# A change to a kernel

A Trainium2 kernel in raw Bass. Each change is traced through the code before it is run; then its result is given, and at the end why.

## The inputs

From the reference program:

~~~python
kernel_name = 'mk_flamingo_gated_d1_seqx_r4_2a2c68'
~~~

The reference program's inputs, by name, type and shape:

~~~text
x: float32 [4, 1024, 256]
ctx_1024: float32 [4, 77, 256]
g_xattn: float32 [1]
g_ffn: float32 [1]
L0_xattn_W_q: float32 [256, 256]
L0_xattn_b_q: float32 [256]
L0_xattn_W_k: float32 [256, 256]
L0_xattn_b_k: float32 [256]
L0_xattn_W_v: float32 [256, 256]
L0_xattn_b_v: float32 [256]
L0_xattn_W_o: float32 [256, 256]
L0_xattn_b_o: float32 [256]
L0_ffn_ln_g: float32 [256]
L0_ffn_ln_b: float32 [256]
L0_ffn_Wr: float32 [256, 7]
L0_ffn_W1: float32 [7, 256, 1024]
L0_ffn_W3: float32 [7, 256, 1024]
L0_ffn_W2: float32 [7, 1024, 256]
L0_ffn_W1s: float32 [256, 1024]
L0_ffn_W3s: float32 [256, 1024]
L0_ffn_W2s: float32 [1024, 256]
~~~

## The kernel

This version passes the check below. Parts that the changes do not touch are left out, as marked.

~~~python
from contextlib import ExitStack
import concourse.bass as bass
import concourse.mybir as mybir
F32 = mybir.dt.float32
F32R = mybir.dt.float32r
I32 = mybir.dt.int32
U32 = mybir.dt.uint32
ALU = mybir.AluOpType
ACT = mybir.ActivationFunctionType
AX = mybir.AxisListType
P = 128
B, S, D = 4, 1024, 256
SK = 77
H, DH = 16, 16
FF = 1024
E = 7
CAP = 732
EPS = 1e-5
T = B * S
N = 512
TT = N // P
NB = T // N
KD = D // P
NF = FF // P
# ... lines 25 to 28 left out
HALF = CAP // 2
# ... lines 30 to 34 left out
RING = 4
# ... lines 36 to 89 left out
def period(do, b):
# ... lines 91 to 136 left out
    if not b.at(NB - 2):
# ... lines 138 to 140 left out
def last_period(do, b):
# ... lines 142 to 174 left out
    for k in range(NF):
# ... lines 176 to 188 left out
    down(NF - 2, b)
    down(NF - 1, b)
    do("shared_out", b)
def token_blocks(eng, steps):
# ... lines 193 to 195 left out
    start, end = Turn(0, 0), Turn(NB // 2 - 1, 1)
    first_period(do, start)
    period(do, start.next())
    with eng.Fori(1, NB // 2 - 1) as i:
        period(do, Turn(i, 0))
        period(do, Turn(i, 1))
    period(do, Turn(NB // 2 - 1, 0))
# ... lines 203 to 228 left out
class Steps:
    def __init__(self, eng, sem, base):
        self.eng, self.sem, self.base, self.k = eng, sem, base, 0
# ... lines 232 to 234 left out
    def wait(self):
        self.eng.wait_ge(self.sem, self.base + self.k)
def build(nc, a, out):
# ... lines 238 to 262 left out
    gT = ar(114, 2, RING, N)
# ... lines 264 to 285 left out
    sil = [af(40, N), af(42, N)]
    xn = af(44, TT, D)
    gf = sb("hidden", [P, 2, N])
# ... lines 289 to 294 left out
    sh_stage = [af(32, WCOLS // 2), af(40, WCOLS // 2), gf.rearrange("p a n -> p (a n)")]
# ... lines 296 to 325 left out
    bank = [ctx.enter_context(nc.psum_tensor(f"bank{j}", [P, 512], F32)) for j in range(8)]
# ... lines 327 to 357 left out
    a_ready b_ready sil_done gmul_done gh_ready gl_ready acc_ready acc_done out_stored0 out_stored1
# ... lines 359 to 361 left out
    sig = {n: sem(n) for n in names}
# ... lines 363 to 380 left out
        before = 32 if buf == 0 else 0
# ... lines 382 to 388 left out
    def _(sp):
# ... lines 390 to 434 left out
        def load_keys(b):
            if b.c == 0:
# ... lines 437 to 446 left out
                for base, part in ((0, 0), (32, 0), (64, 1)):
                    for w in range(2):
                        sp.dma_start(kst[base + 16 * w:base + 16 * w + 16, :, w, :].bitcast(F32), ks[part, w, :, :, bt, :])\
                          .then_inc(sig["kst_loaded"], 16)
        def stack_queries(b):
# ... lines 452 to 454 left out
            for r in range(4):
                for base in (0, 64):
                    sp.dma_start(qst[base:base + 32, r::4, :].bitcast(F32), q_of(b)[32 * r:32 * r + 32, 0].bitcast(F32)).then_inc(sig["qst_loaded"], 16)
# ... lines 458 to 465 left out
        def store_z(b):
            sp.wait_ge(sig["z_ready"], (b.n + 1) * TT)
            sp.dma_start(z_rows[b.n], zb).then_inc(sig["z_stored"], 16)
            if not (b.at(NB - 2) or b.at(NB - 1)):
                sp.dma_start(xb[b.c], x_rows[b.n + 2]).then_inc(x_loaded[b.c], 16)
        def store_out(b):
            if b.at(NB - 1):
# ... lines 473 to 484 left out
        def first_weights(b):
            store_z(b)
            if b.at(NB - 1):
# ... lines 488 to 492 left out
        for c in range(2):
            sp.wait_ge(out_stored[c], 16 * NB // 2 + 16 * c)
        sp.wait_ge(sig["scattered"], 16 * NR * E)
    @block.gpsimd
    def _(pool):
# ... lines 498 to 503 left out
        pool.affine_select(out=ident[:, :], in_=ident[:, :], compare_op=ALU.not_equal, fill=1.0, base=0,
# ... lines 505 to 508 left out
        do(pool.affine_select(out=kneg, in_=kneg.bitcast(F32), compare_op=ALU.not_equal, fill=-1.0, base=0,
# ... lines 510 to 513 left out
        do(pool.affine_select(out=lower[:, :], in_=mones[:, :], compare_op=ALU.is_gt, fill=0.0, base=0,
# ... lines 515 to 531 left out
        def split_shared():
            for n in range(NPIECE):
                m, col, h = n // NSTEP0, n % NSTEP0 * PIECE, n // 2
                pool.wait_ge(sig["wsplit_hi"], NSTEP0 + n + 1)
                pool.tensor_tensor(W0[:, 1, m, col:col + PIECE], sh_stage[h % 3][:, n % 2 * PIECE:(n % 2 + 1) * PIECE],
                                   W0[:, 0, m, col:col + PIECE].bitcast(F32), ALU.subtract).then_inc(sig["wsplit_lo"], 1)
        def attention_lo(b, half):
# ... lines 539 to 542 left out
            for k in range(KD):
                pool.wait_ge(sig["ah_ready"], b.n * KD + k + 1)
                aT = q_of(b)
                pool.tensor_tensor(aT[:, 1, k], att[:, k], aT[:, 0, k].bitcast(F32), ALU.subtract)\
# ... lines 547 to 566 left out
        def route_const(ch):
            if ch > 0:
                return
            pool.wait_ge(sig["lg_done"], NB)
            pool.wait_ge(sig["z_stored"], 16 * NB)
            pool.iota(r_em8, pattern=[[0, NTT], [1, E]], base=-8, channel_multiplier=0,
                      allow_small_or_imprecise_dtypes=True).then_inc(sig["r_const"], 1)
            pool.iota(r_tok, pattern=[[P, NTT]], base=1, channel_multiplier=1,
                      allow_small_or_imprecise_dtypes=True).then_inc(sig["r_const"], 1)
            pool.iota(r_iota, pattern=[[1, P]], base=0, channel_multiplier=0,
                      allow_small_or_imprecise_dtypes=True).then_inc(sig["r_const"], 1)
            pool.iota(r_steps, pattern=[[RT, NR]], base=RT, channel_multiplier=0,
                      allow_small_or_imprecise_dtypes=True).then_inc(sig["r_const"], 1)
            pool.memset(r_ones, 1.0).then_inc(sig["r_const"], 1)
            for n in range(NPIECE):
# ... lines 582 to 584 left out
                pool.tensor_tensor(W1_[:, 1, m, cols], stage[matrix(Turn(0, 0), m)[0]][:, cols],
                                   W1_[:, 0, m, cols].bitcast(F32), ALU.subtract).then_inc(sig["wsplit_lo"], 1)
# ... lines 587 to 608 left out
        for c in range(2):
            pool.wait_ge(out_stored[c], 16 * NB // 2 + 16 * c)
# ... lines 611 to 624 left out
    @block.scalar
    def _(act):
        def split_attention(j):
            act.copy(wat[:, 0, j], watt_stage[:, j]).then_inc(sig["wsplit_hi"], 1)
        def project_keys():
            act.wait_ge(sig["ctx_loaded"], 16 * KD)
            act.copy(ctx_s[:, 0], ctx_f.rearrange("p k b t -> p k (b t)")).then_inc(sig["ctx_hi"], 1)
            act.wait_ge(sig["wk_loaded"], 16)
            split_attention(1)
            act.wait_ge(sig["wq_loaded"], 16)
            split_attention(0)
            act.wait_ge(sig["bk_loaded"], 16)
            for k in range(KD):
                act.wait_ge(sig["kps_ready"], k + 1)
                act.activation(k_s[:, 0, k], bank[k][:, 0:B * SK], ACT.Identity, bias=bk[:, k:k + 1])\
                   .then_inc(sig["k_hi"], 1)
            act.wait_ge(sig["consts_loaded"], 16 * NCONST)
            act.activation(tgx[:, :], gx[:, :], ACT.Tanh).then_inc(sig["tanh_done"], 1)
            act.activation(tgf[:, :], gy[:, :], ACT.Tanh).then_inc(sig["tanh_done"], 1)
        def project_values():
            act.wait_ge(stage_loaded[0], 32)
            for j in (2, 3):
                split_attention(j)
            act.copy(wrs[:, :, 0:E], wrf[:, :, :]).then_inc(sig["wr_hi"], 1)
        def split_shared(h):
            act.wait_ge(shared_loaded[h % 3], 16 * (h // 3 + 1))
            for j in range(2):
                m, col = h // 2, (h % 2 * 2 + j) * PIECE
                act.copy(W0[:, 0, m, col:col + PIECE], sh_stage[h % 3][:, j * PIECE:(j + 1) * PIECE])\
                   .then_inc(sig["wsplit_hi"], 1)
        def transpose_x(b):
            for k in range(KD):
                act.wait_ge(sig["xT_ready"], b.n * KD + k + 1)
                act.copy(xT[:, 0, k], bank[6 + k][:, :]).then_inc(sig["xh_ready"], 1)
        def queries(b):
            for k in range(KD):
                act.wait_ge(sig["q_ready"], b.n * KD + k + 1)
                act.activation(q_of(b)[:, 0, k], bank[4 + k][:, :], ACT.Identity, bias=bq[:, k:k + 1])\
                   .then_inc(sig["qh_ready"], 1)
        def maxima_T(b):
            act.wait_ge(sig["mT_ready"], b.n + 1)
            if b.at(1):
                act.wait_ge(sig["qst_loaded"], 16 * NQST)
                act.wait_ge(sig["qst_rest_loaded"], 16)
            act.copy(mtr[:, :], bank[maxT_bank(b)][0:H, :]).then_inc(sig["mtr_ready"], 1)
        def exps(b, p):
            act.wait_ge(sig["scores_ready"], b.n * NPAIR + p + 1)
            if p >= 2:
                act.wait_ge(sig["pv_done"], b.n * NPAIR + p - 1)
            for w in range(2):
                last = act.activation(prob[p % 2][0:SK, w], bank[2 * (p % 2) + w][0:SK, :], ACT.Exp, scale=DH ** -0.5)
            last.then_inc(sig["exp_done"], 1)
        def first_scores(b):
            for p in range(2):
                exps(b, p)
        def scores(b, half):
            for p in range(2 + 2 * half, 4 + 4 * half):
                exps(b, p)
                if b.at(0):
                    split_shared(p - 2)
            if half == 0:
                return
            act.wait_ge(sig["attn_done"], b.n * NG + 2)
            act.copy(q_of(b)[:, 0, 0], att[:, 0]).then_inc(sig["ah_ready"], 1)
        def attention_hi(b):
            act.wait_ge(sig["attn_done"], (b.n + 1) * NG)
            act.copy(q_of(b)[:, 0, 1], att[:, 1]).then_inc(sig["ah_ready"], 1)
        def transpose_z(b):
            for k in range(KD):
                act.wait_ge(sig["zT_ready"], b.n * KD + k + 1)
                act.activation(hTs[b.c][:, 0, k], bank[z_bank(b) + k][:, :], ACT.Identity, bias=lnb[:, k:k + 1],
                               scale=lng[:, k:k + 1]).then_inc(sig["hh_ready"], 1)
        def logits(b):
            act.wait_ge(sig["lg_ready"], b.n + 1)
            act.copy(lgs[:, :], bank[6 if b.at(0) else 5][0:2 * E, :]).then_inc(sig["lgs_ready"], 1)
        def hidden_hi(b, f):
# ... lines 701 to 712 stand in the diff
            m, j = n // 4, n % 4
            buf, loaded = matrix(e, m)
            if j == 0:
                act.wait_ge(stage_loaded[buf], loaded)
            dst = (W1_ if e.c == 0 else W0)[:, 0, m, j * PIECE:(j + 1) * PIECE]
            act.copy(dst, stage[buf][:, j * PIECE:(j + 1) * PIECE]).then_inc(sig["wsplit_hi"], 1)
        def xe_hi(e, g):
            k, half = g % KD, g // KD
            ps = bank[XE_BANK[g] if e.at(0) else 7]
            act.wait_ge(sig["xeT_ready"], e.n * 4 + g + 1)
            act.activation(xe[e.c][:, 0, k, half * HALF:(half + 1) * HALF], ps[:, 0:HALF], ACT.Identity,
                           bias=lnb[:, k:k + 1], scale=lng[:, k:k + 1]).then_inc(sig["xe_hi"], 1)
        def first_pieces(k):
            for n in range(3 * k, 3 * k + 3):
                split_piece(Turn(0, 0), n)
        def choose(ch):
            first_pieces(ch)
        def count():
            act.wait_ge(sig["r_onehots"], 1)
            act.activation(r_e2, r_d, ACT.Exp).then_inc(sig["rexp_done"], 1)
            first_pieces(2)
        def place(k, part):
            if k == 1 and part == 0:
                first_pieces(3)
        def store_last(b):
            if b.at(NB - 1):
                act.wait_ge(sig["acc_done"], NB * TT)
                act.dma_start(out_rows[b.n], x1[b.c]).then_inc(out_stored[b.c], 16)
        def first_tokens():
            for g in range(4):
                xe_hi(Turn(0, 0), g)
        token_blocks(act, {"project_keys": project_keys, "project_values": project_values,
                           "first_scores": first_scores, "scores": scores, "attention_hi": attention_hi,
                           "transpose_x": transpose_x, "queries": queries, "maxima_T": maxima_T,
                           "transpose_z": transpose_z, "logits": logits, "up": up, "last_hidden": last_hidden,
                           "choose": choose, "count": count, "place": place,
                           "first_tokens": first_tokens, "shared_out": store_last})
# ... lines 750 to 764 stand in the diff
                    xe_hi(e.next(), XT_AT.index(n))
        with_experts(act, expert)
    @block.vector
    def _(dve):
        def split_attention(n, j):
            dve.wait_ge(sig["wsplit_hi"], n + 1)
            dve.tensor_tensor(wat[:, 1, j], watt_stage[:, j], wat[:, 0, j].bitcast(F32), ALU.subtract)\
               .then_inc(sig["wsplit_lo"], 1)
        def project_keys():
            dve.wait_ge(sig["ctx_hi"], 1)
            dve.tensor_tensor(ctx_s[:, 1], ctx_f.rearrange("p k b t -> p k (b t)"), ctx_s[:, 0].bitcast(F32),
                              ALU.subtract).then_inc(sig["ctx_lo"], 1)
            split_attention(0, 1)
            split_attention(1, 0)
        def keys_lo():
            for k in range(KD):
                dve.wait_ge(sig["k_hi"], k + 1)
                dve.scalar_tensor_tensor(out=k_s[:, 1, k], in0=bank[k][:, 0:B * SK], scalar=bk[:, k:k + 1],
                                         in1=k_s[:, 0, k].bitcast(F32), op0=ALU.add, op1=ALU.subtract)\
                   .then_inc(sig["k_lo"], 1)
            dve.wait_ge(sig["tanh_done"], 2)
            dve.tensor_scalar(tbo[:, :], tbo[:, :], tgx[:, 0:1], None, ALU.mult).then_inc(sig["tbo_ready"], 1)
        def project_values():
            split_attention(2, 2)
            split_attention(3, 3)
            dve.wait_ge(sig["wr_hi"], 1)
            dve.tensor_tensor(wrs[:, :, E:2 * E], wrf[:, :, :], wrs[:, :, 0:E].bitcast(F32), ALU.subtract)\
               .then_inc(sig["wr_ready"], 1)
            for b in range(B):
                dve.wait_ge(sig["vps_ready"], b + 1)
                dve.tensor_tensor(vall[0:SK, b], bank[2 + b % 2][0:SK, 0:D], bvb[:, :], ALU.add)\
                   .then_inc(sig["v_ready"], 1)
        def norm_stats(st, which, src, ready):
            for t in range(TT):
                st.did(dve.bn_stats(stt[which][:, t], src[:, t]))
            st.wait()
            apart(dve)
            for t in range(TT):
                last = dve.bn_aggr(mv[which][:, t], stt[which][:, t])
                if t < TT - 1:
                    st.did(last)
            last.then_inc(ready, 1)
        def norm(b):
            st = Steps(dve, sig["dve_s1"], b.n * 7)
            dve.wait_ge(x_loaded[b.c], (b.i + 1) * 16)
            dve.wait_ge(sig["xn_ready"], b.n * TT)
            norm_stats(st, 0, xb[b.c], sig["mv_ready"])
            assert st.k == 7
            dve.wait_ge(sig["rstd_ready"], b.n + 1)
            dve.wait_ge(sig["mv_ready"], b.n + 1)
            st.wait()
            for t in range(TT):
                dve.tensor_scalar(xn[:, t], xb[b.c][:, t], mv[0][:, t, 0:1], rstd[0][:, t:t + 1], ALU.subtract, ALU.mult)\
                   .then_inc(sig["xn_ready"], 1)
        def transpose_x(b):
            for k in range(KD):
                dve.wait_ge(sig["xh_ready"], b.n * KD + k + 1)
                dve.tensor_tensor(xT[:, 1, k], bank[6 + k][:, :], xT[:, 0, k].bitcast(F32), ALU.subtract)\
                   .then_inc(sig["xl_ready"], 1)
        def queries(b):
            for k in range(KD):
                dve.wait_ge(sig["qh_ready"], b.n * KD + k + 1)
                dve.scalar_tensor_tensor(out=q_of(b)[:, 1, k], in0=bank[4 + k][:, :], scalar=bq[:, k:k + 1],
                                         in1=q_of(b)[:, 0, k].bitcast(F32), op0=ALU.add, op1=ALU.subtract)\
                   .then_inc(sig["ql_ready"], 1)
        def maxima(b, t):
            dve.wait_ge(sig["m_ready"], b.n * TT + t + 1)
            for j, (h0, h1) in enumerate(MAX_HEADS):
                last = dve.tensor_reduce(mx[:, t, h0:h1],
                                         bank[max_banks(b, t)[j]][:, 0:(h1 - h0) * SK].rearrange("p (h t) -> p h t", t=SK), AX.X, ALU.max)
            last.then_inc(sig["m_done"], 1)
        def scores(b, half):
            dve.wait_ge(sig["z_stored"], b.n * 16)
            for g in range(2 * half, 2 * half + 2):
                dve.wait_ge(sig["pv_done"], b.n * NPAIR + 2 * g + 2)
                dve.wait_ge(sig["hl_ready"], b.n * KD)
                dve.wait_ge(sig["attn_done"], b.n * NG + g)
                va, dn = (slice(0, 64), slice(64, 128)) if g % 2 == 0 else (slice(64, 128), slice(0, 64))
                dve.reciprocal(rc[va, :], bank[4 + g % 2][dn, :]).then_inc(sig["recip_done"], 1)
                dve.wait_ge(sig["recip_done"], b.n * NG + g + 1)
                dve.tensor_tensor(att[va, g // 2], bank[4 + g % 2][va, :], rc[va, :], ALU.mult)\
                   .then_inc(sig["attn_done"], 1)
        def project(b):
            st = Steps(dve, sig["dve_s2"], b.n * 7)
            dve.wait_ge(sig["xb_ready"], (b.n + 1) * TT)
            dve.wait_ge(out_stored[b.c], b.i * 16 + 16 * b.c)
            for t in range(TT):
                dve.wait_ge(sig["oproj_ready"], b.n * TT + t + 1)
                dve.scalar_tensor_tensor(out=x1[b.c][:, t], in0=bank[project_bank(b, t)][:, 0:D], scalar=tgx[:, 0:1],
                                         in1=xb[b.c][:, t], op0=ALU.mult, op1=ALU.add).then_inc(sig["x1_ready"], 1)
            dve.wait_ge(sig["x1_ready"], (b.n + 1) * TT)
            dve.wait_ge(sig["z_ready"], b.n * TT)
            norm_stats(st, 1, x1[b.c], sig["mv2_ready"])
            assert st.k == 7
        def norm2(b):
            dve.wait_ge(sig["rstd2_ready"], b.n + 1)
            dve.wait_ge(sig["mv2_ready"], b.n + 1)
            dve.wait_ge(sig["dve_s2"], (b.n + 1) * 7)
            for t in range(TT):
                dve.tensor_scalar(zb[:, t], x1[b.c][:, t], mv[1][:, t, 0:1], rstd[1][:, t:t + 1], ALU.subtract, ALU.mult)\
                   .then_inc(sig["z_ready"], 1)
        def transpose_z(b):
            for k in range(KD):
                dve.wait_ge(sig["hl_ready"], b.n * KD + k)
                dve.wait_ge(sig["hh_ready"], b.n * KD + k + 1)
                dve.tensor_scalar(hf[:, :], bank[z_bank(b) + k][:, :], lng[:, k:k + 1], lnb[:, k:k + 1], ALU.mult, ALU.add)\
                   .then_inc(sig["hf_ready"], 1)
                dve.wait_ge(sig["hf_ready"], b.n * KD + k + 1)
                dve.tensor_tensor(hTs[b.c][:, 1, k], hf[:, :], hTs[b.c][:, 0, k].bitcast(F32), ALU.subtract)\
                   .then_inc(sig["hl_ready"], 1)
        def logits_T(b):
            dve.wait_ge(sig["lgT_ready"], b.n + 1)
            dve.tensor_copy(lgall[:, bass.ds(b.n * TT, TT), :],
                            bank[7 if b.at(0) else 3][:, 0:64].rearrange("p (t e) -> p t e", t=TT)[:, :, 0:2 * E]).then_inc(sig["lg_done"], 1)
        def hidden_lo(b, f):
            dve.wait_ge(sig["gh_ready"], b.n * NF + f + 1)
# ... lines 881 to 894 stand in the diff
            for t in range(TT):
                dve.wait_ge(sig["acc_ready"], b.n * TT + t // 2 * 2 + 2)
                dve.scalar_tensor_tensor(out=x1[b.c][:, t], in0=bank[6 + t // 2][:, t % 2 * D:t % 2 * D + D],
                                         scalar=tgf[:, 0:1], in1=x1[b.c][:, t], op0=ALU.mult, op1=ALU.add)\
                   .then_inc(sig["acc_done"], 1)
        rst = Steps(dve, sig["route_step"], 0)
        def do(ins):
            rst.did(ins)
            rst.wait()
        def choose(ch):
            fl = lambda v: v.rearrange("p t e -> p (t e)")
            bc = lambda v: v.unsqueeze(2).broadcast_to([P, NTT, E])
            if ch == 0:
                dve.wait_ge(sig["lg_done"], NB)
                dve.wait_ge(sig["r_const"], 5)
                do(dve.tensor_tensor(r_lg, lgall[:, :, 0:E], lgall[:, :, E:2 * E], ALU.add))
            else:
                do(dve.scalar_tensor_tensor(out=fl(r_lg), in0=fl(r_oh[:, 0]), scalar=-3e38, in1=fl(r_lg),
                                            op0=ALU.mult, op1=ALU.add))
            do(dve.tensor_reduce(r_m[:, ch], r_lg, AX.X, ALU.max))
            do(dve.tensor_tensor(r_tmp, r_lg, bc(r_m[:, ch]), ALU.is_equal))
            do(dve.tensor_tensor(r_tmp, r_tmp, r_em8, ALU.mult))
            do(dve.tensor_reduce(r_i[:, ch], r_tmp, AX.X, ALU.min))
            do(dve.tensor_tensor(r_oh[:, ch], r_em8, bc(r_i[:, ch]), ALU.is_equal))
            if ch == 1:
                dve.tensor_tensor(r_d, r_m[:, 1], r_m[:, 0], ALU.subtract).then_inc(sig["r_onehots"], 1)
        def count():
            dve.wait_ge(sig["rexp_done"], 1)
            do(dve.tensor_scalar(r_d, r_e2, 1.0, None, ALU.add))
            do(dve.reciprocal(r_g[:, 0], r_d))
            do(dve.tensor_scalar(r_g[:, 0], r_g[:, 0], tgf[:, 0:1], None, ALU.mult))
            do(dve.tensor_tensor(r_g[:, 1], r_g[:, 0], r_e2, ALU.mult))
            dve.wait_ge(sig["r_counts"], 2)
            do(dve.tensor_copy(r_tot, bank[4][:, 0:2 * NTT * E].rearrange("p (t e) -> p t e", e=E)))
            for e in range(E):
                rst.did(dve.tensor_tensor_scan(r_inc[:, :, e], r_ones, r_tot[:, :, e], 0.0, ALU.mult, ALU.add))
            rst.wait()
            do(dve.tensor_tensor(r_inc, r_inc, r_tot, ALU.subtract))
            do(dve.tensor_tensor(r_inc, bank[3][:, 0:2 * NTT * E].rearrange("p (t e) -> p t e", e=E), r_inc, ALU.add))
            do(dve.tensor_tensor(r_inc, r_inc, r_oh.rearrange("p c t e -> p (c t) e"), ALU.mult))
            do(dve.tensor_reduce(r_pos, r_inc, AX.X, ALU.add))
        def onehot_columns(m):
            n = m * OHV
            if n >= 2 * OHV:
                dve.wait_ge(sig["oh_used"], n - OHV)
            dve.tensor_tensor(r_val[m % 2][:, :, 1], r_iota[:, 0:NSL].unsqueeze(1).broadcast_to([P, OHV, NSL]),
                              r_hi[:, n:n + OHV].unsqueeze(2).broadcast_to([P, OHV, NSL]), ALU.is_equal)\
               .then_inc(sig["oh_column"], 1)
        def slots():
            reached = r_inc.rearrange("p t e -> p (t e)")[:, 0:2 * NTT * NR].rearrange("p (t k) -> p t k", k=NR)
            do(dve.tensor_tensor(reached, r_pos.unsqueeze(2).broadcast_to([P, 2 * NTT, NR]),
                                 r_steps.unsqueeze(1).broadcast_to([P, 2 * NTT, NR]), ALU.is_ge))
            do(dve.tensor_reduce(r_ge, reached, AX.X, ALU.add))
            do(dve.tensor_scalar(r_hi, r_i.rearrange("p c t -> p (c t)"), float(NR), 8.0 * NR, ALU.mult, ALU.add))
            do(dve.tensor_tensor(r_hi, r_hi, r_ge, ALU.add))
            do(dve.scalar_tensor_tensor(out=r_lo, in0=r_ge, scalar=-float(RT), in1=r_pos, op0=ALU.mult, op1=ALU.add))
            do(dve.tensor_scalar(r_ge, r_pos, float(CAP), None, ALU.is_ge))
            last = dve.scalar_tensor_tensor(out=r_lo, in0=r_ge, scalar=1e6, in1=r_lo, op0=ALU.mult, op1=ALU.add)
            last.then_inc(sig["slots_ready"], 1)
            dve.wait_ge(sig["slots_ready"], 1)
            onehot_columns(0)
            onehot_columns(1)
        def onehot_rows(first, last):
            for n in range(first, last):
                if n >= OHV and n % OHV == OHB and n + OHB < 2 * NTT:
                    onehot_columns(n // OHV + 1)
                if n >= OHB:
                    dve.wait_ge(sig["oh_used"], n - OHB + 1)
                dve.tensor_scalar(r_row[:, n % OHB], r_iota[:, 0:RT], r_lo[:, n:n + 1], None, ALU.is_equal)\
                   .then_inc(sig["oh_row"], 1)
        def place(k, part):
            onehot_rows(*placed(k, part))
        def table():
            dve.wait_ge(sig["oh_used"], 2 * NTT)
            tk = r_val[0][:, 0, 0]
            do(dve.tensor_copy(tabw[0:RT, :], bank[5][0:RT, NSL:2 * NSL]))
            do(dve.tensor_scalar(tk[0:RT], bank[5][0:RT, 0:NSL], -1.0, None, ALU.add))
            do(dve.tensor_scalar(tabg[0:RT, :], tk[0:RT], 0.0, None, ALU.max))
            do(dve.tensor_scalar(r_val[0][0:RT, 0, 1], tk[0:RT], 0.0, 2.0 * T, ALU.is_lt, ALU.mult))
            dve.tensor_tensor(tabs[0:RT, :], tk[0:RT], r_val[0][0:RT, 0, 1], ALU.add).then_inc(sig["tab_done"], 1)
            dve.wait_ge(sig["tab_done"], 1)
            dve.tensor_copy(gidx[0:RT, :], tabg[0:RT, 0:NR]).then_inc(sig["gather_idx"], 1)
        def xe_lo(e, g):
            k, half = g % KD, g // KD
            cols = slice(half * HALF, (half + 1) * HALF)
            ps = bank[XE_BANK[g] if e.at(0) else 7]
            dve.wait_ge(sig["xe_lo"], e.n * 4 + g)
            dve.wait_ge(sig["xe_hi"], e.n * 4 + g + 1)
            dve.tensor_scalar(hf[:, 0:HALF], ps[:, 0:HALF], lng[:, k:k + 1], lnb[:, k:k + 1], ALU.mult, ALU.add)\
               .then_inc(sig["xe_f"], 1)
            dve.wait_ge(sig["xe_f"], e.n * 4 + g + 1)
            dve.tensor_tensor(xe[e.c][:, 1, k, cols], hf[:, 0:HALF], xe[e.c][:, 0, k, cols].bitcast(F32), ALU.subtract)\
               .then_inc(sig["xe_lo"], 1)
        def first_tokens():
            for g in range(4):
                xe_lo(Turn(0, 0), g)
        token_blocks(dve, {"project_keys": project_keys, "keys_lo": keys_lo, "project_values": project_values, "norm": norm, "scores": scores, "transpose_x": transpose_x, "project": project,
                           "queries": queries, "norm2": norm2, "transpose_z": transpose_z, "logits_T": logits_T,
                           "maxima": maxima, "up": up, "last_hidden": last_hidden, "shared_out": shared_out,
                           "choose": choose, "count": count,
                           "slots": slots, "place": place, "table": table, "first_tokens": first_tokens})
        def index_now(e):
            dve.tensor_copy(sidx[e.c][0:RT, :], tabs[0:RT, bass.ds(e.n * NR, NR)]).then_inc(sig["sidx_ready"], 1)
            dve.tensor_copy(gw[e.c][0:RT, :], tabw[0:RT, bass.ds(e.n * NR, NR)]).then_inc(sig["gw_ready"], 1)
        def split_piece(e, n):
            m, j = n // 4, n % 4
            buf, _ = matrix(e, m)
            dve.wait_ge(sig["wsplit_hi"], e.n * NPIECE + 4 * NSTEP0 + n + 1)
            w = W1_ if e.c == 0 else W0
            cols = slice(j * PIECE, (j + 1) * PIECE)
            dve.tensor_tensor(w[:, 1, m, cols], stage[buf][:, cols], w[:, 0, m, cols].bitcast(F32), ALU.subtract)\
               .then_inc(sig["wsplit_lo"], 1)
        def y_out(e, half):
            if half == 0:
                dve.wait_ge(sig["gw_ready"], e.n + 1)
                dve.wait_ge(sig["ye_free"], e.n + 1)
            for t in range(NR // 2):
                dve.wait_ge(sig["acc_ready"], T // P + (e.n * 2 + half) * (NR // 2) + t + 1)
                r = half * (NR // 2) + t
                dve.tensor_scalar(ye[0:RT, r, :], bank[4 + t][0:RT, 0:D], gw[e.c][0:RT, r:r + 1], None, ALU.mult)\
                   .then_inc(sig["acc_done"], 1)
        def expert(e):
            base = NB * NF + e.n * 2 * NF
            dve.wait_ge(sig["acc_done"], T // P + e.n * NR)
            index_now(e)
            if not e.at(E - 1):
# ... lines 1021 to 1037 stand in the diff
                    xe_lo(e.next(), XT_AT.index(n))
                if n == NF + 1:
                    y_out(e, 0)
            y_out(e, 1)
        with_experts(dve, expert)
    @block.tensor
    def _(pe):
        def three(o, lhs, rhs, first, last):
            pe.matmul(o, lhs[0], rhs[0], start=first, stop=False)
            pe.matmul(o, lhs[0], rhs[1], start=False, stop=False)
            return pe.matmul(o, lhs[1], rhs[0], start=False, stop=last)
        def project_keys():
            pe.wait_ge(sig["ctx_lo"], 1)
            pe.wait_ge(sig["wsplit_lo"], 1)
            for m in range(KD):
                for k in range(KD):
                    last = three(bank[m][:, 0:B * SK], [wat[:, j, 1, k, m * P:(m + 1) * P] for j in range(2)],
                                 [ctx_s[:, j, k] for j in range(2)], k == 0, k == KD - 1)
                last.then_inc(sig["kps_ready"], 1)
        def project_values():
            pe.wait_ge(sig["wsplit_lo"], NSTEP0 - 1)
            for b in range(B):
                if b >= 2:
                    pe.wait_ge(sig["v_ready"], b - 1)
                for k in range(KD):
                    last = three(bank[2 + b % 2][0:SK, 0:D], [ctx_s[:, j, k, b * SK:(b + 1) * SK] for j in range(2)],
                                 [wat[:, j, 2, k] for j in range(2)], k == 0, k == KD - 1)
                last.then_inc(sig["vps_ready"], 1)
        def transpose_x(b):
            if b.at(0):
                pe.wait_ge(sig["ident_ready"], 1)
            if b.at(2):
                pe.wait_ge(sig["lg_done"], 1)
            for k in range(KD):
                for t in range(TT):
                    if k == 0:
                        pe.wait_ge(sig["xn_ready"], b.n * TT + t + 1)
                    mm = pe.transpose(bank[6 + k][:, t * P:(t + 1) * P], xn[:, t, k * P:(k + 1) * P], ident[:, :])
                mm.then_inc(sig["xT_ready"], 1)
        def queries(b):
            pe.wait_ge(sig["xl_ready"], (b.n + 1) * KD)
            if b.at(0):
                pe.wait_ge(sig["wsplit_lo"], 2)
            elif b.at(1):
                pe.wait_ge(sig["m_done"], TT)
            else:
                pe.wait_ge(sig["x1_ready"], b.n * TT - 1)
            for m in range(KD):
                for k in range(KD):
                    mm = three(bank[4 + m][:, :], [wat[:, j, 0, k, m * P:(m + 1) * P] for j in range(2)],
                               [xT[:, j, k] for j in range(2)], k == 0, k == KD - 1)
                mm.then_inc(sig["q_ready"], 1)
        def maxima(b, t):
            if b.at(0):
                if t == 0:
                    pe.wait_ge(sig["v_ready"], B)
                    pe.wait_ge(sig["k_lo"], KD)
                    pe.wait_ge(sig["ql_ready"], KD)
                    pe.wait_ge(sig["kbd_loaded"], 128)
                elif t >= 2:
                    pe.wait_ge(sig["m_done"], t - 1)
            elif b.at(1):
                pe.wait_ge(sig["m_done"], TT + max(t - 1, 0))
                if t == 0:
                    pe.wait_ge(sig["ql_ready"], 2 * KD)
            else:
                pe.wait_ge(sig["m_done"], b.n * TT + t)
                if t == 0:
                    pe.wait_ge(sig["x1_ready"], b.n * TT)
                    pe.wait_ge(sig["ql_ready"], (b.n + 1) * KD)
                    if b.c == 0:
                        pe.wait_ge(sig["kbd_loaded"], (b.i + 1) * 128)
                if t == 1:
                    pe.wait_ge(sig["lg_done"], b.n)
            for j, (h0, h1) in enumerate(MAX_HEADS):
                for k in range(KD):
# ... lines 1114 to 1142 left out
        def first_scores(b):
# ... lines 1144 to 1149 left out
            else:
                pe.wait_ge(sig["gmul_done"], (b.n - 1) * NF)
# ... lines 1152 to 1168 left out
                    pe.wait_ge(sig["x1_ready"], b.n * TT + t - banks + 1)
                for k in range(KD):
                    mm = three(bank[project_bank(b, t)][:, 0:D], [q_of(b)[:, j, k, t * P:(t + 1) * P] for j in range(2)],
                               [wat[:, j, 3, k] for j in range(2)], k == 0, k == KD - 1)
                mm.then_inc(sig["oproj_ready"], 1)
        def transpose_z(b):
            if b.at(0):
                pe.wait_ge(sig["m_done"], 2 * TT)
            elif not b.at(NB - 1):
                pe.wait_ge(sig["m_done"], (b.n + 1) * TT + 1)
            for k in range(KD):
                for t in range(TT):
                    if k == 0:
                        pe.wait_ge(sig["z_ready"], b.n * TT + t + 1)
                    mm = pe.transpose(bank[z_bank(b) + k][:, t * P:(t + 1) * P], zb[:, t, k * P:(k + 1) * P], ident[:, :])
                mm.then_inc(sig["zT_ready"], 1)
        def logits(b):
            if b.at(0):
                pe.wait_ge(sig["wr_ready"], 1)
            pe.wait_ge(sig["hl_ready"], (b.n + 1) * KD)
            for k in range(KD):
                for j in range(2):
                    mm = pe.matmul(bank[6 if b.at(0) else 5][0:2 * E, :], wrs[:, k, :], hTs[b.c][:, j, k], start=(k + j == 0),
                                   stop=(k + j == 2))
            mm.then_inc(sig["lg_ready"], 1)
        def logits_T(b):
            pe.wait_ge(sig["lgs_ready"], b.n + 1)
            apart(pe)
            for t in range(TT):
                mm = pe.transpose(bank[7 if b.at(0) else 3][:, 16 * t:16 * t + 2 * E], lgs[:, t * P:(t + 1) * P], ident[0:2 * E, 0:2 * E])
            mm.then_inc(sig["lgT_ready"], 1)
        def up(b, f):
            if b.at(0) and f == 0:
                pe.wait_ge(sig["wsplit_lo"], 4 * NSTEP0)
            for w, ready in ((0, sig["a_ready"]), (1, sig["b_ready"])):
                if w == 0 and f >= 2:
                    pe.wait_ge(sig["gmul_done"], b.n * NF + f - 1)
                if w == 1 and f >= 1:
                    pe.wait_ge(sig["sil_done"], b.n * NF + f)
                for k in range(KD):
                    mm = three(bank[(2 * f + w) % 3][:, :],
                               [W0[:, j, w, k * FF + f * P:k * FF + (f + 1) * P] for j in range(2)],
                               [hTs[b.c][:, j, k] for j in range(2)], k == 0, k == KD - 1)
                mm.then_inc(ready, 1)
        def down(b, f):
            pe.wait_ge(sig["gl_ready"], b.n * NF + f + 1)
            for t in range(TT):
                o = bank[6 + t // 2][:, t % 2 * D:t % 2 * D + D]
                lhs = [gT[:, j, f % RING, t * P:(t + 1) * P] for j in range(2)]
                rhs = [W0[:, j, 2, f * D:(f + 1) * D] for j in range(2)]
                pe.matmul(o, lhs[0], rhs[0], start=(f == 0 and t % 2 == 0), stop=False, skip_group_check=True)
                pe.matmul(o, lhs[0], rhs[1], start=False, stop=False, skip_group_check=True)
                mm = pe.matmul(o, lhs[1], rhs[0], start=False, stop=(f == NF - 1), skip_group_check=True)
                if f == NF - 1:
                    mm.then_inc(sig["acc_ready"], 1)
        def count():
            pe.wait_ge(sig["r_onehots"], 1)
            oh = r_oh.rearrange("p c t e -> p (c t e)")
            pe.matmul(bank[3][:, 0:2 * NTT * E], lower[:, :], oh, start=True, stop=True).then_inc(sig["r_counts"], 1)
            pe.matmul(bank[4][:, 0:2 * NTT * E], mones[:, :], oh, start=True, stop=True).then_inc(sig["r_counts"], 1)
        def place(k, part):
            for n in range(*placed(k, part)):
                pe.wait_ge(sig["oh_row"], n + 1)
                pe.wait_ge(sig["oh_val"], 2 * (n // OHV + 1))
                mm = pe.matmul(bank[5][0:RT, 0:2 * NSL], r_row[:, n % OHB],
                               r_val[n // OHV % 2][:, n % OHV].rearrange("p a b -> p (a b)"),
                               start=(n == 0), stop=(n == 2 * NTT - 1))
                mm.then_inc(sig["oh_used"], 1)
        def xpose(e, g):
            k, half = g % KD, g // KD
            pe.wait_ge(sig["gathered"], (e.n + 1) * NR * 16)
            if not e.at(0):
                pe.wait_ge(sig["xe_lo"], e.n * 4 + g)
            ps = bank[XE_BANK[g] if e.at(0) else 7]
            for t in range(NR // 2):
                mm = pe.transpose(ps[:, t * RT:(t + 1) * RT], xg[0:RT, half * (NR // 2) + t, k * P:(k + 1) * P],
# ... lines 1245 to 1250 stand in the diff
                          "first_scores": first_scores, "scores": scores, "project": project, "transpose_z": transpose_z, "logits": logits,
                          "logits_T": logits_T, "up": up, "down": down, "count": count, "place": place,
                          "first_tokens": first_tokens})
        def expert(e):
            base = NB * NF + e.n * 2 * NF
            w = W1_ if e.c == 0 else W0
            def down(n):
                half, f = n // NF, n % NF
                pe.wait_ge(sig["gl_ready"], base + n + 1)
                if f == 0:
                    pe.wait_ge(sig["acc_done"], T // P + (e.n * 2 + half) * (NR // 2))
                for t in range(NR // 2):
                    mm = three(bank[4 + t][0:RT, 0:D], [gT[:, j, n % RING, t * RT:(t + 1) * RT] for j in range(2)],
                               [w[:, j, 2, f * D:(f + 1) * D] for j in range(2)], f == 0, f == NF - 1)
                    if f == NF - 1:
                        mm.then_inc(sig["acc_ready"], 1)
            pe.wait_ge(sig["wsplit_lo"], e.n * NPIECE + 4 * NSTEP0 + NPIECE)
            pe.wait_ge(sig["xe_lo"], e.n * 4 + 2)
            pe.wait_ge(sig["gmul_done"], base)
            pe.wait_ge(sig["gmul_done"], NB * NF)
            for n in range(2 * NF):
                half, f = n // NF, n % NF
                if n == 2:
                    pe.wait_ge(sig["xe_lo"], e.n * 4 + 4)
                if n >= 2:
                    pe.wait_ge(sig["gmul_done"], base + n - 1)
                for m, ready in ((0, sig["a_ready"]), (1, sig["b_ready"])):
                    for k in range(KD):
                        mm = three(bank[2 * (n % 2) + m][:, 0:HALF],
                                   [w[:, j, m, k * FF + f * P:k * FF + (f + 1) * P] for j in range(2)],
                                   [xe[e.c][:, j, k, half * HALF:(half + 1) * HALF] for j in range(2)],
                                   k == 0, k == KD - 1)
                    mm.then_inc(ready, 1)
                if not e.at(E - 1) and n in XT_AT:
                    xpose(e.next(), XT_AT.index(n))
                if n >= 2:
                    down(n - 2)
            down(2 * NF - 2)
            down(2 * NF - 1)
        with_experts(pe, expert)
    ctx.close()
INS = {"x": "x", "ctxT": "ctx_1024", "g_xattn": "g_xattn", "g_ffn": "g_ffn",
       "WqT": "L0_xattn_W_q", "WkT": "L0_xattn_W_k", "WvT": "L0_xattn_W_v", "WoT": "L0_xattn_W_o"}
SAME = ["L0_xattn_b_q", "L0_xattn_b_k", "L0_xattn_b_v", "L0_xattn_b_o", "L0_ffn_ln_g", "L0_ffn_ln_b", "L0_ffn_Wr",
        "L0_ffn_W1", "L0_ffn_W3", "L0_ffn_W2", "L0_ffn_W1s", "L0_ffn_W3s", "L0_ffn_W2s"]
def kernel(**inputs):
    import concourse.bacc as bacc
    import numpy as np
    from concourse.bass_utils import run_bass_kernel_spmd
    nc = bacc.Bacc("TRN2", target_bir_lowering=False, num_devices=1)
    arrays, aps = {}, {}
    for name, src in [*INS.items(), *((n, n) for n in SAME)]:
        v = np.asarray(inputs[src])
        if name.endswith("T"):
            v = np.swapaxes(v, -1, -2)
        v = np.ascontiguousarray(v)
        arrays[f"in_{name}"] = v
        aps[name] = nc.dram_tensor(f"in_{name}", v.shape, mybir.dt.from_np(v.dtype), kind="ExternalInput").ap()
    out = nc.dram_tensor("out_0", (B, S, D), F32, kind="ExternalOutput").ap()
    build(nc, aps, out)
    r = run_bass_kernel_spmd(nc, [arrays], core_ids=[0])
    return r.results[0]["out_0"]
~~~

## The check

Each version is built for the chip and then run in the instruction-level simulator with its race detector on. The run must end, and the outputs must be finite and agree with the reference within bounds. A version can fail by a data race, a semaphore race, a deadlock, NaN or inf, wrong values, a read of memory that it has not written, or a refusal by the build. The simulator fills memory that was never written with NaN and refuses most reads of bytes that still belong to an earlier tile.

## Change 1, to the kernel above

~~~diff
--- before.py
+++ after.py
@@ -701,12 +701,12 @@
             act.wait_ge(sig["gmul_done"], b.n * NF + f + 1)
             act.copy(gT[:, 0, f % RING], gf[:, f % 2]).then_inc(sig["gh_ready"], 1)
         def up(b, f):
+            if f >= 1:
+                hidden_hi(b, f - 1)
             act.wait_ge(sig["a_ready"], b.n * NF + f + 1)
             if f >= 2:
                 act.wait_ge(sig["gmul_done"], b.n * NF + f - 1)
             act.activation(sil[f % 2], bank[2 * f % 3][:, :], ACT.Silu).then_inc(sig["sil_done"], 1)
-            if f >= 1:
-                hidden_hi(b, f - 1)
         def last_hidden(b):
             hidden_hi(b, NF - 1)
         def split_piece(e, n):
@@ -750,15 +750,13 @@
         def expert(e):
             base = NB * NF + e.n * 2 * NF
             for n in range(2 * NF + 1):
-                if n < 2 * NF:
-                    act.wait_ge(sig["a_ready"], base + n + 1)
-                    if n >= 2:
-                        act.wait_ge(sig["gmul_done"], base + n - 1)
-                    act.activation(sil[n % 2][:, 0:HALF], bank[2 * (n % 2)][:, 0:HALF], ACT.Silu)\
-                       .then_inc(sig["sil_done"], 1)
                 if n >= 1:
                     act.wait_ge(sig["gmul_done"], base + n)
                     act.copy(gT[:, 0, (n - 1) % RING, 0:HALF], gf[:, (n - 1) % 2, 0:HALF]).then_inc(sig["gh_ready"], 1)
+                if n < 2 * NF:
+                    act.wait_ge(sig["a_ready"], base + n + 1)
+                    act.activation(sil[n % 2][:, 0:HALF], bank[2 * (n % 2)][:, 0:HALF], ACT.Silu)\
+                       .then_inc(sig["sil_done"], 1)
                 if not e.at(E - 1) and n < NPIECE:
                     split_piece(e.next(), n)
                 if not e.at(E - 1) and n in XT_AT:
@@ -881,14 +879,14 @@
             dve.tensor_tensor(gT[:, 1, f % RING], gf[:, f % 2], gT[:, 0, f % RING].bitcast(F32), ALU.subtract)\
                .then_inc(sig["gl_ready"], 1)
         def up(b, f):
+            if f >= 1:
+                hidden_lo(b, f - 1)
             dve.wait_ge(sig["b_ready"], b.n * NF + f + 1)
             dve.wait_ge(sig["sil_done"], b.n * NF + f + 1)
             if f >= 2:
                 dve.wait_ge(sig["gl_ready"], b.n * NF + f - 1)
             dve.tensor_tensor(gf[:, f % 2], bank[(2 * f + 1) % 3][:, :], sil[f % 2], ALU.mult)\
                .then_inc(sig["gmul_done"], 1)
-            if f >= 1:
-                hidden_lo(b, f - 1)
         def last_hidden(b):
             hidden_lo(b, NF - 1)
         def shared_out(b):
@@ -1021,17 +1019,17 @@
                 dve.wait_ge(sig["gathered"], (e.n + 1) * NR * 16)
                 dve.tensor_copy(gidx[0:RT, :], tabg[0:RT, bass.ds((e.n + 1) * NR, NR)]).then_inc(sig["gather_idx"], 1)
             for n in range(2 * NF + 1):
+                if n >= 1:
+                    dve.wait_ge(sig["gh_ready"], base + n)
+                    dve.tensor_tensor(gT[:, 1, (n - 1) % RING, 0:HALF], gf[:, (n - 1) % 2, 0:HALF],
+                                      gT[:, 0, (n - 1) % RING, 0:HALF].bitcast(F32), ALU.subtract)\
+                       .then_inc(sig["gl_ready"], 1)
                 if n < 2 * NF:
                     dve.wait_ge(sig["b_ready"], base + n + 1)
                     dve.wait_ge(sig["sil_done"], base + n + 1)
                     dve.wait_ge(sig["gl_ready"], base + max(n - 1, 0))
                     dve.tensor_tensor(gf[:, n % 2, 0:HALF], bank[2 * (n % 2) + 1][:, 0:HALF], sil[n % 2][:, 0:HALF],
                                       ALU.mult).then_inc(sig["gmul_done"], 1)
-                if n >= 1:
-                    dve.wait_ge(sig["gh_ready"], base + n)
-                    dve.tensor_tensor(gT[:, 1, (n - 1) % RING, 0:HALF], gf[:, (n - 1) % 2, 0:HALF],
-                                      gT[:, 0, (n - 1) % RING, 0:HALF].bitcast(F32), ALU.subtract)\
-                       .then_inc(sig["gl_ready"], 1)
                 if not e.at(E - 1) and n < NPIECE:
                     split_piece(e.next(), n)
                 if not e.at(E - 1) and n in XT_AT:
@@ -1245,6 +1243,7 @@
                                   ident[0:RT, 0:RT])
             mm.then_inc(sig["xeT_ready"], 1)
         def first_tokens():
+            pe.wait_ge(sig["gmul_done"], NB * NF - 1)
             for g in range(4):
                 xpose(Turn(0, 0), g)
         token_blocks(pe, {"project_keys": project_keys, "project_values": project_values, "transpose_x": transpose_x, "queries": queries, "maxima": maxima, "maxima_T": maxima_T,
~~~

### Trace

1. Hunks in order.
- ACT `up`: `hidden_hi(b, f - 1)` moves ahead of the SiLU (gf, gT hi, sil, banks 0 to 2, gmul_done, gh_ready, a_ready).
- ACT `expert`: the copy into `gT[:, 0]` moves ahead of the SiLU, and the SiLU's `gmul_done >= base + n - 1` wait goes.
- DVE `up`: `hidden_lo(b, f - 1)` moves ahead of the product into gf (gl_ready, gT lo).
- DVE `expert`: the same swap.
- PE `first_tokens`: gains `pe.wait_ge(sig["gmul_done"], NB * NF - 1)`, which is 63, as NB = 8 and NF = 8.

2. Can the swapped order deadlock? Block 0, by hand.
- f=0: PE fills bank 0 (a) and bank 1 (b) with no `sil_done` or `gmul_done` wait. ACT SiLU(0), DVE product(0), gmul_done = 1.
- f=1: ACT `hidden_hi(0)` waits gmul_done 1 and gives gh_ready 1. SiLU(1) waits a_ready 2; PE's a(1) goes to bank 2 with no gmul wait. DVE `hidden_lo(0)` waits gh_ready 1 and gives gl_ready 1; product(1) waits b_ready 2, sil_done 2.
- f=2: PE a(2) waits gmul_done 1, b(2) waits sil_done 2. ACT copy(1) waits gmul_done 2.
- f=7: copy(6) waits 7, then SiLU(7); subtract(6), then product(7). `last_hidden` serves 7.
Every new edge points to an earlier product or to an operation placed earlier in the same step, so these edges close no cycle.

3. Is sil[f % 2] overwritten early in the expert, where a wait was removed? SiLU(n) overwrites what product n-2 read, needing base+n-1. For n >= 1 the copy just before it waits `gmul_done >= base + n`, which is stronger, on the same sequencer. For n=0, `a_ready >= base + 1` follows PE's `pe.wait_ge(sig["gmul_done"], base)`. The removed wait is covered.

4. gf, two slots. Product(f) overwrites slot f % 2, read by copy(f-2) and subtract(f-2). `gl_ready >= b.n * NF + f - 1` still stands, and subtract(f-2) itself waited for gh_ready. At f=0 and 1 of the token loop the previous block's subtracts had waited for the ACT reads, and the product's `b_ready` wait covers the subtracts: PE's b matmuls come after its `down(7)` of that block, which waited for their `gl_ready`. Same-engine read after write, product(f-1) to subtract(f-1): the subtract waits gh_ready f, whose copy waited gmul_done f. That semaphore path is what the Trainium skill's VectorE page asks for in place of its DRAIN.

5. gT, ring of 4. Copy(f-1) overwrites the slot of f-5. It formerly followed a_ready f+1; does it now run before PE's down(f-5) has read? It waits gmul_done f; product(f-1) waited b_ready f; in the expert loop down(n-2) follows the matmuls of n, so the matmuls of n-1 come after down(n-4). The Trainium skill's TensorE page says MATMULs start and complete in program order, so down(n-5) is over. The token loop's down placement is in left-out lines, but the printed tail, `down(NF - 2, b)` and `down(NF - 1, b)`, fits the same lag of two.

6. PSUM banks 0 to 2. a(f) goes to bank 2f % 3, formerly b(f-2), guarded by gmul_done f-1. b(f) goes where a(f-1) was, guarded by sil_done f. Expert banks `2 * (n % 2) + m` wait gmul_done base+n-1. All these are explicit and unmoved.

7. What was implied by gl_ready? Formerly gl_ready f+1 came after product(f+1); now it proves only product(f). PE's down(5) therefore used to prove product(6), and no longer does. Product(6) of the last block reads bank 13 % 3 = 1, so an XE_BANK entry of 1 would be exposed. The added wait for 63 is exactly product(6), restoring that fact.
Can it hang? Product(6) is issued in DVE's step up(6), so `first_tokens` must come after PE's up(6). Its place in `last_period` is left out; it needs the complete routing table and gather, which puts it late. Other places: `first_scores` has its own gmul_done wait, the expert start waits `NB * NF`, and expert down waits acc_done.

8. Next expert's weights. `split_piece(e.next(), 0)` overwrites expert e-1's buffer. On ACT it still follows `a_ready >= base + 1`, after all of e-1's downs on PE; DVE's split waits wsplit_hi. xe for the next expert comes later still. This ordering survives.

9. Semaphores: each of sil_done, gh_ready, gl_ready, gmul_done keeps its one incrementing engine and its count per step. Operands are unchanged.

10. Weighing: no printed line gives a fault. The riskiest new access is the first token transpose into a bank of the up ring, closed by the added `gmul_done` wait of 63. The remaining doubt is the unseen place of `first_tokens` and some unseen bank choices. The forecast is a pass.

Verdict before the run: it passes the check (chance of passing: 86 in 100).

### Result

The version passed the check.

## Why change 1 passed

A near version failed with a data race:

~~~text
PsumBankConflict: PSUM bank conflict (core 0): PE WRITE(bank1) and the earlier DVE READ(bank1) both use PSUM bank 1, partitions 0-31, and nothing orders them: the earlier instruction is DVE instruction #736 and engine PE is only synchronized with DVE instructions through #735.
Prior Instruction I-3524 : DVE TensorTensor wait:S[gl_ready]>=61 out=[dt.float32@hidden_set:[[1024, 128], [1, 512]]] in=[dt.float32@bank1_set:[[512, 128], [1, 512]], dt.float32@float_data_set+10240:[[12288, 128], [1, 512]]] op=AluOpType.mult  update:S[gmul_done]++1
[cut]
~~~

From that version to this one:

~~~diff
--- before.py
+++ after.py
@@ -1244,4 +1244,5 @@
             mm.then_inc(sig["xeT_ready"], 1)
         def first_tokens():
+            pe.wait_ge(sig["gmul_done"], NB * NF - 1)
             for g in range(4):
                 xpose(Turn(0, 0), g)
~~~

The weakest place is bank 1 at the end of the last token block. Product f=6 there reads `bank[(2 * f + 1) % 3]`, which is 13 % 3 = 1, and raises `gmul_done` to 56 + 7 = 63.

Before the change, DVE issued product(6) ahead of `hidden_lo(b, 5)`. PE's `down(5)`, waiting for `gl_ready` 62, therefore also learned that product(6) was over. The swapped `up` puts subtract(5) first, so 62 proves only product(5). PE's `up` at f=7 asks for `gmul_done` 62, again only product(5).

The near version lacks `pe.wait_ge(sig["gmul_done"], NB * NF - 1)`. Its message names the product waiting for `gl_ready` >= 61, that is 56 + 6 - 1, so f=6. PE was synchronized through #735, one instruction short of #736; #735 is likely subtract(5). The PE write is not named by id; as the wait added in `first_tokens` is the whole difference, it is likely one of that function's transposes.

The added wait, 64 - 1 = 63, is product(6). The rule comes from the message and the Trainium skill's PSUM page: two engines touching one bank and quadrant must be ordered.

On a chip. No chip run of this version is shown, and a pass in the simulator leaves that open.

The trace in hindsight. Step 7 decided it: `gl_ready` f+1 now proves only product(f), so bank 1 loses its guard and the wait for 63 restores it. The near run confirms the bank, the product and the missing order.

Step 7 rested on unseen lines for the place of `first_tokens` and for `XE_BANK`, which it posed as a conditional. Step 5 took the token loop's `down` lag from the printed tail alone. The pass settles, for the simulator, that the wait for 63 does not hang and that the unseen placement is sound there.

To carry over. When a consumer's publish is moved ahead of the next producer step on one engine, list what its semaphore used to prove by program order. Check every other engine that reuses a PSUM bank on the strength of that count.
